# A change to a kernel

A Trainium2 kernel in raw Bass. Each change is traced through the code before it is run; then its result is given, and at the end why.

## The inputs

From the reference program:

~~~python
kernel_name = 'mk_conv_seq_d1_conv_nchw256_r2_31b3e3'
_drawn_inputs = setup_inputs
def setup_inputs(seed: int=0):
    np.random.seed(seed)
    _w = jnp.asarray
    def _rec_inputs():
        import jax
        import jax.numpy as jnp
        _gk = jax.random.key(seed)
        x = 7.22e-05 + 1 * jax.random.normal(jax.random.fold_in(_gk, 1), (8, 128, 32, 32), jnp.float32)
        return x
    x = _rec_inputs()
    def _L0_conv_setup():
        import jax, jax.numpy as jnp
        import numpy as np
        BN_EPS = 1e-05
        key = jax.random.key(seed)
        ks = jax.random.split(key, 8)
        B, C, H, W = (8, 128, 32, 32)
        Ci = 64
        s_in = 1.0 / np.sqrt(C)
        s_int = 1.0 / np.sqrt(Ci)
        return {'x': jax.random.normal(ks[0], (B, C, H, W), jnp.float32), 'w_g': jax.random.normal(ks[1], (Ci, C), jnp.float32) * s_in, 'b_g': jnp.zeros((Ci,), jnp.float32), 'w_theta': jax.random.normal(ks[2], (Ci, C), jnp.float32) * s_in, 'b_theta': jnp.zeros((Ci,), jnp.float32), 'w_phi': jax.random.normal(ks[3], (Ci, C), jnp.float32) * s_in, 'b_phi': jnp.zeros((Ci,), jnp.float32), 'w_out': jax.random.normal(ks[4], (C, Ci), jnp.float32) * s_int, 'b_out': jnp.zeros((C,), jnp.float32), 'bn_gamma': jnp.ones((C,), jnp.float32), 'bn_beta': jnp.zeros((C,), jnp.float32), 'bn_mean': jnp.zeros((C,), jnp.float32), 'bn_var': jnp.ones((C,), jnp.float32)}
    _L0_conv_all = _L0_conv_setup()
    _L0_conv_in = {k: v for k, v in _L0_conv_all.items() if k in ('w_g', 'b_g', 'w_theta', 'b_theta', 'w_phi', 'b_phi', 'w_out', 'b_out', 'bn_gamma', 'bn_beta', 'bn_mean', 'bn_var')}
    del _L0_conv_all
    return {'x': x, 'L0_conv_w_g': _L0_conv_in['w_g'], 'L0_conv_b_g': _L0_conv_in['b_g'], 'L0_conv_w_theta': _L0_conv_in['w_theta'], 'L0_conv_b_theta': _L0_conv_in['b_theta'], 'L0_conv_w_phi': _L0_conv_in['w_phi'], 'L0_conv_b_phi': _L0_conv_in['b_phi'], 'L0_conv_w_out': _L0_conv_in['w_out'], 'L0_conv_b_out': _L0_conv_in['b_out'], 'L0_conv_bn_gamma': _L0_conv_in['bn_gamma'], 'L0_conv_bn_beta': _L0_conv_in['bn_beta'], 'L0_conv_bn_mean': _L0_conv_in['bn_mean'], 'L0_conv_bn_var': _L0_conv_in['bn_var']}
def setup_inputs(seed=0):
    import zlib
    import numpy as np
    out = dict(_drawn_inputs(seed))
    spreads = {'L0_conv_b_g': (0.0, 0.1),
     'L0_conv_b_theta': (0.0, 0.1),
     'L0_conv_b_phi': (0.0, 0.1),
     'L0_conv_b_out': (0.0, 0.1),
     'L0_conv_bn_gamma': (1.0, 0.2),
     'L0_conv_bn_beta': (0.0, 0.1),
     'L0_conv_bn_mean': (0.0, 0.1),
     'L0_conv_bn_var': (1.0, 0.2)}
    factors = {}
    for name, (base, spread) in spreads.items():
        noise = np.random.default_rng([zlib.crc32(name.encode()), seed]).standard_normal(out[name].shape)
        drawn = base * np.exp(spread * noise) if base else spread * noise
        out[name] = jnp.asarray(drawn.astype(out[name].dtype))
    for name, factor in factors.items():
        out[name] = (out[name] * factor).astype(out[name].dtype)
    return out
~~~

## The kernel

This version passes the check below. Lines that stand in the diff are not repeated here, as marked.

~~~python
# ... lines 1 to 4 stand in the diff
    F32 = mybir.dt.float32
    F32R = mybir.dt.float32r
    F16 = mybir.dt.float16
    ALU = mybir.AluOpType
    ACT = mybir.ActivationFunctionType
    AX = mybir.AxisListType
    B, C, H, W = x.shape
    N = H * W
    CI = w_g_t.shape[1]
    P = 128
    BANK = 512
    EPS = 1e-5
    PROB_SCALE = 2.0 ** 15
    G_TOP = 2.0 ** 14
    G_LEAST = 1e-30
    MT = N // P
    TILES = B * MT
    HALF_TILES = BANK // P
# ... lines 23 to 30 stand in the diff
    with ExitStack() as ctx:
        def sbuf(name, shape, dt):
            return ctx.enter_context(nc.sbuf_tensor(name, shape, dt))
        def psum(name, shape, dt=F32):
# ... lines 35 to 47 stand in the diff
        hi = sbuf("hi", [P, N], F32R)
        lo = sbuf("lo", [P, N], F32R)
        theta_hl = [sbuf(f"theta_hl{i}", [P, N], F32R) for i in range(2)]
        phi_hh = [sbuf(f"phi_hh{i}", [P, N], F32R) for i in range(2)]
        phi_ll = [sbuf(f"phi_ll{i}", [P, N], F32R) for i in range(2)]
        g_raw = sbuf("g_raw", [P, MT, CI], F32)
        g_scaled = sbuf("g_scaled", [P, MT, CI], F32)
        g_parts = [sbuf(f"g_parts{i}", [P, MT, 2 * CI], F16) for i in range(2)]
        g_peak = sbuf("g_peak", [P, 2], F32)
# ... lines 57 to 78 stand in the diff
        ident_ready = sem("ident_ready")
        bn_step = sem("bn_step")
# ... lines 81 to 86 stand in the diff
        lo_ready = sem("lo_ready")
        g_ready = sem("g_ready")
        g_out = sem("g_out")
        g_peak_ready = sem("g_peak_ready")
        g_peak_everywhere = sem("g_peak_everywhere")
        g_unit_ready = sem("g_unit_ready")
        g_factor_ready = sem("g_factor_ready")
        g_hi_ready = sem("g_hi_ready")
        g_scaled_ready = sem("g_scaled_ready")
        g_split = sem("g_split")
        resid_ready = sem("resid_ready")
        scores_ready = sem("scores_ready")
        max_ready = sem("max_ready")
        probs_ready = sem("probs_ready")
        flipped = sem("flipped")
        pt_hi_ready = sem("pt_hi_ready")
# ... lines 103 to 111 stand in the diff
        block = ctx.enter_context(nc.Block())
        def tile_at(it, k):
            return it * STEPS + k
        def half_at(it, k):
            return it * (STEPS // HALF_TILES) + k // HALF_TILES
        def image_at(it, k):
            return it * (STEPS // MT) + k // MT
        def exists(index, count):
            return not isinstance(index, int) or 0 <= index < count
        def wait(eng, semaphore, value):
            if not isinstance(value, int) or value > 0:
                eng.wait_ge(semaphore, value)
        def run_steps(eng, step):
            for k in range(MT):
                step(0, k)
            with eng.Fori(0, B // 2 - 1) as it:
                for k in range(MT, MT + STEPS):
                    step(it, k)
            for k in range(MT, STEPS + LAG):
# ... lines 131 to 143 stand in the diff
                    return
                part = (k // HALF_TILES) % PER_IMAGE
                ring = (k // MT) % 2
                sp.wait_ge(result_ready, h + 1)
                cols = slice(part * BANK, (part + 1) * BANK)
                dst = out_v[:, image_at(it, k), cols] if isinstance(h, int) else \
                    out_v[:, bass.ds(image_at(it, k), 1), cols]
                sp.dma_start(dst, resid[ring][:, cols]).then_inc(stored[ring], 16)
            def restack(target, to, source, start, r):
                sp.dma_start(target[to:to + CI, :].bitcast(F32),
# ... lines 154 to 175 stand in the diff
                image(it, 0)
# ... lines 177 to 184 stand in the diff
        def _(pool):
            nc.gpsimd.memset(ident[:, :], 0.0).then_inc(ident_zero, 1)
# ... lines 187 to 253 stand in the diff
                    slot, ring = (k - 2) % HALF_TILES, (k - 2) // HALF_TILES % 2
                    if slot == 0:
                        wait(act, y_ready, half_at(it, k - 2) - 1)
                    for c in range(2):
                        act.wait_ge(flipped, 2 * t + c + 1)
                        nc.scalar.activation(
                            pt_hi[ring][:, c * HALF_TILES:(c + 1) * HALF_TILES, slot * P:(slot + 1) * P],
                            ps_flip[c][:, :].rearrange("p (a n) -> p a n", n=P),
                            ACT.Copy, scale=PROB_SCALE).then_inc(pt_hi_ready, 1)
# ... lines 263 to 278 stand in the diff
            nc.vector.tensor_tensor(INV, GAMMA, RSTD, ALU.mult).then_inc(bn_step, 1)
            dve.wait_ge(bn_step, 3)
            nc.vector.tensor_tensor(MEAN_INV, MEAN, INV, ALU.mult).then_inc(bn_step, 1)
            dve.wait_ge(bn_step, 4)
# ... lines 283 to 288 stand in the diff
                dve.wait_ge(scores_ready, t + 1)
# ... lines 290 to 310 stand in the diff
                    dve.wait_ge(conv_ready, h + 1)
                    dve.wait_ge(resid_ready, image_at(it, k - 11) + 1)
# ... lines 313 to 330 stand in the diff
                    dve.wait_ge(g_peak_everywhere, image + 1)
                    nc.vector.tensor_scalar(out=g_unit[:, r:r + 1], in0=g_peak_all[:, r:r + 1],
                                            scalar1=G_LEAST, scalar2=1.0 / G_TOP,
# ... lines 334 to 339 stand in the diff
                    for c in range(2):
                        where = (slice(None), slice(c * HALF_TILES, (c + 1) * HALF_TILES),
                                 slice(slot * P, (slot + 1) * P))
                        dve.wait_ge(pt_hi_ready, 2 * t + c + 1)
                        nc.vector.scalar_tensor_tensor(
                            out=pt_lo[ring][where], in0=ps_flip[c][:, :].rearrange("p (a n) -> p a n", n=P),
                            scalar=PROB_SCALE, in1=pt_hi[ring][where],
                            op0=ALU.mult, op1=ALU.subtract).then_inc(pt_lo_ready, 1)
                t = tile_at(it, k + 1)
                if exists(t, TILES):
                    row_maximum(t, k + 1)
# ... lines 351 to 360 stand in the diff
                                            wg[:, :], start=True, stop=True)
# ... lines 362 to 370 stand in the diff
                        cc = slice(c * BANK, (c + 1) * BANK)
# ... lines 372 to 387 stand in the diff
                h, quarter = half_at(it, k - 6), (k - 6) % HALF_TILES
                if exists(h, HALVES):
                    ring, g = (k - 6) // HALF_TILES % 2, g_parts[(k - 6) // MT % 2]
                    if quarter == 0:
# ... lines 392 to 398 stand in the diff
                    for side in range(2):
                        m = 2 * quarter + side
                        last = nc.tensor.matmul(ps_y[side * CI:(side + 1) * CI, :], g[:, m, 0:CI],
                                                pt_lo[ring][:, m, :], start=False, stop=(m >= MT - 2),
# ... lines 403 to 459 stand in the diff
    import concourse.bacc as bacc
    import numpy as np
    from concourse import mybir
# ... lines 463 to 475 stand in the diff
            for name, a in arrays.items()]
    shape = arrays["x_in_dram"].shape
    out = nc.dram_tensor("out_dram", shape, mybir.dt.float32, kind="ExternalOutput").ap()
    build_nonlocal_attention(nc, *args, out)
    return run_bass_kernel_spmd(nc, [arrays], core_ids=[0]).results[0]["out_dram"]
~~~

## The check

Each version is built for the chip and then run in the instruction-level simulator with its race detector on. The run must end, and the outputs must be finite and agree with the reference within bounds. A version can fail by a data race, a semaphore race, a deadlock, NaN or inf, wrong values, a read of memory that it has not written, or a refusal by the build. The simulator fills memory that was never written with NaN and refuses most reads of bytes that still belong to an earlier tile.

## Change 1, to the kernel above

~~~diff
--- before.py
+++ after.py
@@ -1,4 +1,4 @@
-def build_nonlocal_attention(nc, x, w_qk_t, w_g_t, w_out_t, channel_vectors, out):
+def build_nonlocal_attention(nc, x, w_tp_t, w_g_t, w_out_t, channel_vectors, out):
     from contextlib import ExitStack
     import concourse.bass as bass
     from concourse import mybir
@@ -23,8 +23,10 @@
     HALVES = TILES // HALF_TILES
     PER_IMAGE = N // BANK
     STEPS = 2 * MT
-    LAG = 12
+    LAG = 8
     STACKS = 6
+    PROB_RING = 4
+    WARM_UP = 8
     assert (C, CI, MT, PER_IMAGE, HALF_TILES) == (P, P // 2, 8, 2, 4) and B % 2 == 0
     x_v = x.rearrange("b c h w -> c b (h w)")
     out_v = out.rearrange("b c h w -> c b (h w)")
@@ -35,13 +37,13 @@
             return ctx.enter_context(nc.psum_tensor(name, shape, dt))
         def sem(name):
             return ctx.enter_context(nc.semaphore(name))
-        wqk = sbuf("wqk", [P, P], F32)
+        w_tp = sbuf("w_tp", [P, 4 * CI], F32)
         wg = sbuf("wg", [P, CI], F32)
         wout = sbuf("wout", [P, C + 1], F32)
-        vec = sbuf("vec", [P, 6], F32)
+        vec = sbuf("vec", [P, 8], F32)
         ident = sbuf("ident", [P, P], F32)
         bn = sbuf("bn", [P, 8], F32)
-        BIAS_QK, B_OUT, GAMMA, BETA, MEAN, VAR = (vec[:, i:i + 1] for i in range(6))
+        BIAS_TP, BIAS_TT, BIAS_PP, B_OUT, GAMMA, BETA, MEAN, VAR = (vec[:, i:i + 1] for i in range(8))
         VAR_EPS, STD, RSTD, INV, MEAN_INV, BETA_SHIFT, BIAS_SUM, SHIFT = (bn[:, i:i + 1] for i in range(8))
         x_in = [sbuf(f"x_in{i}", [P, N], F32) for i in range(2)]
         qk = sbuf("qk", [P, N], F32)
@@ -57,22 +59,24 @@
         g_peak_all = sbuf("g_peak_all", [P, 2], F32)
         g_unit = sbuf("g_unit", [P, 2], F32)
         g_factor = sbuf("g_factor", [P, 2], F32)
+        y_unit = sbuf("y_unit", [P, 2], F32)
         resid = [sbuf(f"resid{i}", [P, N], F32) for i in range(2)]
-        probs = [sbuf(f"probs{i}", [P, N], F32) for i in range(2)]
+        probs = [sbuf(f"probs{i}", [P, N], F32) for i in range(PROB_RING)]
         neg_max = sbuf("neg_max", [P, STEPS], F32)
         row_sum = sbuf("row_sum", [P, STEPS], F32)
         inv_sum = sbuf("inv_sum", [P, STEPS], F32)
-        row_scale = sbuf("row_scale", [P, STEPS], F32)
         pt_hi = [sbuf(f"pt_hi{i}", [P, MT, BANK], F16) for i in range(2)]
         pt_lo = [sbuf(f"pt_lo{i}", [P, MT, BANK], F16) for i in range(2)]
-        scale_row = sbuf("scale_row", [P, BANK], F32)
         y_norm = sbuf("y_norm", [P, BANK], F32)
         ps_scores = [psum(f"ps_scores{i}", [P, N]) for i in range(2)]
         ps_flip = [psum(f"ps_flip{i}", [P, BANK]) for i in range(2)]
         ps_y = psum("ps_y", [P, BANK])
         ps_misc = psum("ps_misc", [P, BANK])
-        weights_in = sem("weights_in")
-        x_arrived = [sem(f"x_arrived{i}") for i in range(2)]
+        w_tp_in = sem("w_tp_in")
+        w_g_in = sem("w_g_in")
+        w_out_in = sem("w_out_in")
+        vectors_in = sem("vectors_in")
+        x_arrived = [[sem(f"x_arrived{i}{c}") for c in range(PER_IMAGE)] for i in range(2)]
         stacked = [sem(f"stacked{i}") for i in range(2)]
         stored = [sem(f"stored{i}") for i in range(2)]
         ident_zero = sem("ident_zero")
@@ -81,6 +85,9 @@
         bn_std = sem("bn_std")
         g_bias_ready = sem("g_bias_ready")
         shift_ready = sem("shift_ready")
+        first_proj = sem("first_proj")
+        first_hi = sem("first_hi")
+        first_lo = sem("first_lo")
         proj_ready = sem("proj_ready")
         proj_out = sem("proj_out")
         hi_ready = sem("hi_ready")
@@ -103,9 +110,8 @@
         pt_lo_ready = sem("pt_lo_ready")
         y_ready = sem("y_ready")
         inv_sum_ready = sem("inv_sum_ready")
-        row_scale_ready = sem("row_scale_ready")
-        spread_ready = sem("spread_ready")
-        spread_out = sem("spread_out")
+        probs_scaled = sem("probs_scaled")
+        y_unit_ready = sem("y_unit_ready")
         y_scaled = sem("y_scaled")
         conv_ready = sem("conv_ready")
         result_ready = sem("result_ready")
@@ -131,13 +137,16 @@
                 step(B // 2 - 1, k)
         @block.sync
         def _(sp):
-            sp.dma_start(x_in[0][:, :], x_v[:, 0, :]).then_inc(x_arrived[0], 16)
-            sp.dma_start(wqk[:, :], w_qk_t).then_inc(weights_in, 16)
-            sp.dma_start(wg[:, :], w_g_t).then_inc(weights_in, 16)
-            sp.dma_start(wout[0:CI, :], w_out_t).then_inc(weights_in, 16)
-            sp.dma_start(wout[CI:P, :], w_out_t).then_inc(weights_in, 16)
-            sp.dma_start(vec[:, :], channel_vectors).then_inc(weights_in, 16)
-            sp.dma_start(x_in[1][:, :], x_v[:, 1, :]).then_inc(x_arrived[1], 16)
+            def load_x(b, r):
+                for c in range(PER_IMAGE):
+                    cols = slice(c * BANK, (c + 1) * BANK)
+                    src = x_v[:, b, cols] if isinstance(b, int) else x_v[:, bass.ds(b, 1), cols]
+                    sp.dma_start(x_in[r][:, cols], src).then_inc(x_arrived[r][c], 16)
+            load_x(0, 0)
+            sp.dma_start(wg[:, :], w_g_t).then_inc(w_g_in, 16)
+            sp.dma_start(wout[0:CI, :], w_out_t).then_inc(w_out_in, 16)
+            sp.dma_start(wout[CI:P, :], w_out_t).then_inc(w_out_in, 16)
+            load_x(1, 1)
             def store(it, k):
                 h = half_at(it, k)
                 if not exists(h, HALVES):
@@ -154,22 +163,23 @@
                              source[start:start + CI, :].bitcast(F32)).then_inc(stacked[r], 16)
             def image(it, k):
                 b, r = image_at(it, k), (k // MT) % 2
-                store(it, k - 2 * MT)
-                sp.wait_ge(hi_ready, b + 1)
-                restack(theta_hl[r], 0, hi, 0, r)
-                restack(phi_hh[r], 0, hi, CI, r)
-                restack(phi_hh[r], CI, hi, CI, r)
-                sp.wait_ge(lo_ready, b + 1)
-                restack(theta_hl[r], CI, lo, 0, r)
-                restack(phi_ll[r], 0, lo, CI, r)
-                restack(phi_ll[r], CI, lo, CI, r)
                 store(it, k - 2 * MT + HALF_TILES)
+                if exists(b + 1, B):
+                    sp.wait_ge(hi_ready, b + 1)
+                    restack(theta_hl[1 - r], 0, hi, 0, 1 - r)
+                    restack(phi_hh[1 - r], 0, hi, CI, 1 - r)
+                    restack(phi_hh[1 - r], CI, hi, CI, 1 - r)
+                store(it, k - MT)
+                if exists(b + 1, B):
+                    sp.wait_ge(lo_ready, 2 * b + 2)
+                    restack(theta_hl[1 - r], CI, lo, 0, 1 - r)
+                    restack(phi_ll[1 - r], 0, lo, CI, 1 - r)
+                    restack(phi_ll[1 - r], CI, lo, CI, 1 - r)
                 if exists(b + 2, B):
-                    sp.wait_ge(proj_ready, 2 * b + 2)
+                    wait(sp, proj_ready, 2 * b)
                     sp.wait_ge(g_ready, b + 1)
                     sp.wait_ge(resid_ready, b + 1)
-                    src = x_v[:, b + 2, :] if isinstance(b, int) else x_v[:, bass.ds(b + 2, 1), :]
-                    sp.dma_start(x_in[r][:, :], src).then_inc(x_arrived[r], 16)
+                    load_x(b + 2, r)
             image(0, 0)
             image(0, MT)
             with sp.Fori(1, B // 2 - 1) as it:
@@ -177,8 +187,9 @@
                 image(it, MT)
             image(B // 2 - 1, 0)
             image(B // 2 - 1, MT)
-            for k in range(0, STEPS, HALF_TILES):
-                store(B // 2 - 1, k)
+            store(B // 2, -2 * MT + HALF_TILES)
+            store(B // 2, -MT)
+            store(B // 2, -MT + HALF_TILES)
             for r in range(2):
                 sp.wait_ge(stored[r], 16 * HALVES // 2)
         @block.gpsimd
@@ -187,67 +198,94 @@
             pool.wait_ge(ident_zero, 1)
             nc.gpsimd.affine_select(out=ident[:, :], in_=ident[:, :], compare_op=ALU.not_equal, fill=1.0,
                                     base=0, pattern=[[-1, P]], channel_multiplier=1).then_inc(ident_ready, 1)
-            def image(b):
-                r = b % 2
-                pool.wait_ge(proj_out, 2 * b + 2)
-                wait(pool, scores_ready, (b - 1) * MT)
-                if b >= 1:
-                    pool.wait_ge(stacked[1 - r], 16 * STACKS * ((b + 1) // 2))
-                nc.gpsimd.tensor_scalar(out=hi[:, :], in0=qk[:, :], scalar1=1.0, scalar2=0.0,
-                                        op0=ALU.mult, op1=ALU.add).then_inc(hi_ready, 1)
-                pool.wait_ge(hi_ready, b + 1)
-                nc.gpsimd.tensor_tensor(lo[:, :], qk[:, :], hi[:, :].bitcast(F32),
-                                        ALU.subtract).then_inc(lo_ready, 1)
-                pool.wait_ge(g_peak_ready, b + 1)
+            def hold(semaphore, value):
+                if value > 0:
+                    pool.wait_ge(semaphore, value)
+            def step(it, k):
+                b, j, r = image_at(it, k), k % MT, k // MT % 2
+                t = tile_at(it, k - 1)
+                if exists(t, TILES):
+                    p = probs[(k - 1) % PROB_RING]
+                    at = (k - 1) % STEPS
+                    hold(inv_sum_ready, t + 1)
+                    nc.gpsimd.tensor_scalar(out=p[:, :], in0=p[:, :], scalar1=inv_sum[:, at:at + 1],
+                                            scalar2=1.0, op0=ALU.mult, op1=ALU.mult).then_inc(probs_scaled, 1)
+                if j == 0 and exists(b, B):
+                    hold(y_ready, (b - 1) * PER_IMAGE)
+                    hold(g_factor_ready, b + 1)
+                    nc.gpsimd.tensor_scalar(out=g_parts[r][:, :, 0:CI], in0=g_raw[:, :, :],
+                                            scalar1=g_factor[:, r:r + 1], scalar2=1.0,
+                                            op0=ALU.mult, op1=ALU.mult).then_inc(g_hi_ready, 1)
+                    nc.gpsimd.tensor_scalar(out=g_scaled[:, :, :], in0=g_raw[:, :, :],
+                                            scalar1=g_factor[:, r:r + 1], scalar2=1.0,
+                                            op0=ALU.mult, op1=ALU.mult).then_inc(g_scaled_ready, 1)
+                if j == 1 and exists(b, B):
+                    hold(g_hi_ready, b + 1)
+                    hold(g_scaled_ready, b + 1)
+                    nc.gpsimd.tensor_tensor(g_parts[r][:, :, CI:2 * CI], g_scaled[:, :, :],
+                                            g_parts[r][:, :, 0:CI], ALU.subtract).then_inc(g_split, 1)
+                if j == 2 and exists(b + 1, B):
+                    hold(proj_out, 2 * b + 2)
+                    if exists(b - 1, B) or not isinstance(b, int):
+                        hold(stacked[r], it * 16 * STACKS + 16 * STACKS * ((k // MT + 1) // 2))
+                    nc.gpsimd.tensor_scalar(out=hi[:, :], in0=qk[:, :], scalar1=1.0, scalar2=0.0,
+                                            op0=ALU.mult, op1=ALU.add).then_inc(hi_ready, 1)
+                if j in (3, 4) and exists(b + 1, B):
+                    cols = slice((j - 3) * BANK, (j - 2) * BANK)
+                    hold(hi_ready, b + 1)
+                    nc.gpsimd.tensor_tensor(lo[:, cols], qk[:, cols], hi[:, cols].bitcast(F32),
+                                            ALU.subtract).then_inc(lo_ready, 1)
+                if j == 5 and exists(b, B):
+                    hold(shift_ready, 1)
+                    for c in range(PER_IMAGE):
+                        hold(x_arrived[r][c], it * 16 + 16 * (k // STEPS + 1))
+                    hold(stored[r], it * 16 * PER_IMAGE + 16 * PER_IMAGE * (k // STEPS))
+                    nc.gpsimd.tensor_scalar(out=resid[r][:, :], in0=x_in[r][:, :], scalar1=SHIFT, scalar2=1.0,
+                                            op0=ALU.add, op1=ALU.mult).then_inc(resid_ready, 1)
+                if j == 7 and exists(b + 1, B):
+                    spread_peak(b + 1, 1 - r)
+            def spread_peak(b, r):
+                hold(g_peak_ready, b + 1)
                 nc.gpsimd.partition_all_reduce(g_peak_all[:, r:r + 1], g_peak[:, r:r + 1], P,
                                                bass.bass_isa.ReduceOp.max).then_inc(g_peak_everywhere, 1)
-                pool.wait_ge(g_factor_ready, b + 1)
-                wait(pool, y_ready, (b - 1) * PER_IMAGE)
-                nc.gpsimd.tensor_scalar(out=g_parts[r][:, :, 0:CI], in0=g_raw[:, :, :],
-                                        scalar1=g_factor[:, r:r + 1], scalar2=1.0,
-                                        op0=ALU.mult, op1=ALU.mult).then_inc(g_hi_ready, 1)
-                nc.gpsimd.tensor_scalar(out=g_scaled[:, :, :], in0=g_raw[:, :, :],
-                                        scalar1=g_factor[:, r:r + 1], scalar2=1.0,
-                                        op0=ALU.mult, op1=ALU.mult).then_inc(g_scaled_ready, 1)
-                pool.wait_ge(g_hi_ready, b + 1)
-                pool.wait_ge(g_scaled_ready, b + 1)
-                nc.gpsimd.tensor_tensor(g_parts[r][:, :, CI:2 * CI], g_scaled[:, :, :],
-                                        g_parts[r][:, :, 0:CI], ALU.subtract).then_inc(g_split, 1)
-                pool.wait_ge(shift_ready, 1)
-                pool.wait_ge(x_arrived[r], 16 * (b // 2 + 1))
-                wait(pool, stored[r], 16 * PER_IMAGE * (b // 2))
-                nc.gpsimd.tensor_scalar(out=resid[r][:, :], in0=x_in[r][:, :], scalar1=SHIFT, scalar2=1.0,
-                                        op0=ALU.add, op1=ALU.mult).then_inc(resid_ready, 1)
-            for b in range(B):
-                image(b)
+            spread_peak(0, 0)
+            for k in range(TILES + LAG):
+                step(0, k)
         @block.scalar
         def _(act):
-            def evacuate_projection(b, c, source):
-                act.wait_ge(proj_ready, 2 * b + c + 1)
-                wait(act, lo_ready, b)
-                nc.scalar.activation(qk[:, c * BANK:(c + 1) * BANK], source[:, :], ACT.Identity,
-                                     bias=BIAS_QK).then_inc(proj_out, 1)
             def evacuate_g(b, source):
                 act.wait_ge(g_ready, b + 1)
                 wait(act, g_split, b)
                 nc.scalar.activation(g_raw[:, :, :].rearrange("p t c -> p (t c)"), source[:, :],
                                      ACT.Copy).then_inc(g_out, 1)
+            act.dma_start(w_tp[:, :], w_tp_t).then_inc(w_tp_in, 16)
+            act.dma_start(vec[:, :], channel_vectors).then_inc(vectors_in, 16)
             act.wait_ge(bn_step, 1)
             nc.scalar.activation(STD, VAR_EPS, ACT.Sqrt).then_inc(bn_std, 1)
-            act.wait_ge(weights_in, 80)
-            evacuate_projection(0, 0, ps_misc)
-            evacuate_projection(0, 1, ps_y)
+            for n, (target, bias) in enumerate(((theta_hl[0], BIAS_TT), (phi_hh[0], BIAS_PP))):
+                for c in range(PER_IMAGE):
+                    cols = slice(c * BANK, (c + 1) * BANK)
+                    act.wait_ge(first_proj, PER_IMAGE * n + c + 1)
+                    nc.scalar.activation(target[:, cols], ps_scores[n][:, cols], ACT.Identity,
+                                         bias=bias).then_inc(first_hi, 1)
             evacuate_g(0, ps_flip[0])
             def step(it, k):
                 image, j = image_at(it, k), k % MT
-                h = half_at(it, k - 9)
-                if j % HALF_TILES == 1 and exists(h, HALVES):
-                    act.wait_ge(spread_ready, h + 1)
-                    wait(act, y_scaled, h)
-                    nc.scalar.activation(scale_row[:, :], ps_misc[:, :], ACT.Copy).then_inc(spread_out, 1)
-                if j in (2, 4) and exists(image + 1, B):
-                    evacuate_projection(image + 1, j // 2 - 1, ps_misc)
-                if j == 6 and exists(image + 1, B):
+                if j in (1, 2) and exists(image + 1, B):
+                    c = j - 1
+                    act.wait_ge(proj_ready, 2 * image + c + 1)
+                    wait(act, lo_ready, 2 * image)
+                    nc.scalar.activation(qk[:, c * BANK:(c + 1) * BANK], ps_misc[:, :], ACT.Identity,
+                                         bias=BIAS_TP).then_inc(proj_out, 1)
+                h = half_at(it, k - 10)
+                if j % HALF_TILES == 2 and exists(h, HALVES):
+                    r = (k - 10) // MT % 2
+                    act.wait_ge(y_ready, h + 1)
+                    act.wait_ge(y_unit_ready, image_at(it, k - 10) + 1)
+                    wait(act, conv_ready, h)
+                    nc.scalar.activation(y_norm[:, :], ps_y[:, :], ACT.Copy,
+                                         scale=y_unit[:, r:r + 1]).then_inc(y_scaled, 1)
+                if j == 5 and exists(image + 1, B):
                     evacuate_g(image + 1, ps_misc)
                 t = tile_at(it, k - 2)
                 if exists(t, TILES):
@@ -263,16 +301,24 @@
                 t = tile_at(it, k)
                 if exists(t, TILES):
                     act.wait_ge(max_ready, t + 1)
-                    wait(act, flipped, 2 * t - 2)
-                    nc.scalar.activation(probs[k % 2][:, :], ps_scores[k % 2][:, :], ACT.Exp,
+                    wait(act, flipped, 2 * (t - PROB_RING) + 2)
+                    nc.scalar.activation(probs[k % PROB_RING][:, :], ps_scores[k % 2][:, :], ACT.Exp,
                                          bias=neg_max[:, k % STEPS:k % STEPS + 1],
                                          accum_out=row_sum[:, k % STEPS:k % STEPS + 1]).then_inc(probs_ready, 1)
             run_steps(act, step)
         @block.vector
         def _(dve):
-            dve.wait_ge(weights_in, 80)
+            dve.wait_ge(vectors_in, 16)
             nc.vector.tensor_scalar(out=VAR_EPS, in0=VAR, scalar1=EPS, scalar2=None,
                                     op0=ALU.add).then_inc(bn_step, 1)
+            for n, (high, target, bias, rows) in enumerate(((theta_hl[0], theta_hl[0], BIAS_TT, slice(CI, P)),
+                                                            (phi_hh[0], phi_ll[0], BIAS_PP, slice(0, P)))):
+                for c in range(PER_IMAGE):
+                    cols = slice(c * BANK, (c + 1) * BANK)
+                    dve.wait_ge(first_hi, PER_IMAGE * n + c + 1)
+                    nc.vector.scalar_tensor_tensor(out=target[rows, cols], in0=ps_scores[n][rows, cols],
+                                                   scalar=bias[rows, :], in1=high[rows, cols].bitcast(F32),
+                                                   op0=ALU.add, op1=ALU.subtract).then_inc(first_lo, 1)
             dve.wait_ge(bn_std, 1)
             nc.vector.reciprocal(RSTD, STD).then_inc(bn_step, 1)
             dve.wait_ge(bn_step, 2)
@@ -283,6 +329,7 @@
             nc.vector.tensor_tensor(BETA_SHIFT, BETA, MEAN_INV, ALU.subtract).then_inc(bn_step, 1)
             def peak_of_g(b, r):
                 dve.wait_ge(g_out, b + 1)
+                wait(dve, g_peak_everywhere, b - 1)
                 nc.vector.tensor_reduce(out=g_peak[:, r:r + 1], in_=g_raw[:, :, :], op=ALU.max, axis=AX.XY,
                                         apply_absolute_value=True).then_inc(g_peak_ready, 1)
             def row_maximum(t, k):
@@ -290,21 +337,19 @@
                 nc.vector.tensor_reduce(out=neg_max[:, k % STEPS:k % STEPS + 1], in_=ps_scores[k % 2][:, :],
                                         op=ALU.max, axis=AX.X, negate=True).then_inc(max_ready, 1)
             peak_of_g(0, 0)
+            row_maximum(0, 0)
             dve.wait_ge(g_bias_ready, 1)
             nc.vector.tensor_tensor(BIAS_SUM, ps_flip[1][:, 0:1], B_OUT, ALU.add).then_inc(bn_step, 1)
             dve.wait_ge(bn_step, 6)
             nc.vector.scalar_tensor_tensor(out=SHIFT, in0=BIAS_SUM, scalar=INV, in1=BETA_SHIFT,
                                            op0=ALU.mult, op1=ALU.add).then_inc(shift_ready, 1)
-            row_maximum(0, 0)
             def step(it, k):
                 image, j = image_at(it, k), k % MT
-                h = half_at(it, k - 10)
-                if j % HALF_TILES == 2 and exists(h, HALVES):
-                    dve.wait_ge(y_ready, h + 1)
-                    dve.wait_ge(spread_out, h + 1)
-                    wait(dve, conv_ready, h)
-                    nc.vector.tensor_tensor(y_norm[:, :], ps_y[:, :], scale_row[:, :],
-                                            ALU.mult).then_inc(y_scaled, 1)
+                t = tile_at(it, k - 1)
+                if exists(t, TILES):
+                    at = (k - 1) % STEPS
+                    dve.wait_ge(probs_ready, t + 1)
+                    nc.vector.reciprocal(inv_sum[:, at:at + 1], row_sum[:, at:at + 1]).then_inc(inv_sum_ready, 1)
                 h = half_at(it, k - 11)
                 if j % HALF_TILES == 3 and exists(h, HALVES):
                     ring, part = (k - 11) // MT % 2, (k - 11) // HALF_TILES % PER_IMAGE
@@ -313,18 +358,7 @@
                     half = resid[ring][:, part * BANK:(part + 1) * BANK]
                     nc.vector.scalar_tensor_tensor(out=half, in0=ps_misc[:, :], scalar=INV, in1=half,
                                                    op0=ALU.mult, op1=ALU.add).then_inc(result_ready, 1)
-                h = half_at(it, k - 7)
-                if j % HALF_TILES == 3 and exists(h, HALVES):
-                    at = (k - 7) % STEPS
-                    cols = slice(at, at + HALF_TILES)
-                    ring = (k - 7) // MT % 2
-                    dve.wait_ge(probs_ready, HALF_TILES * h + HALF_TILES)
-                    nc.vector.reciprocal(inv_sum[:, cols], row_sum[:, cols]).then_inc(inv_sum_ready, 1)
-                    dve.wait_ge(inv_sum_ready, h + 1)
-                    nc.vector.tensor_scalar(out=row_scale[:, cols], in0=inv_sum[:, cols],
-                                            scalar1=g_unit[:, ring:ring + 1], scalar2=1.0 / PROB_SCALE,
-                                            op0=ALU.mult, op1=ALU.mult).then_inc(row_scale_ready, 1)
-                if j == 7 and exists(image + 1, B):
+                if j == 6 and exists(image + 1, B):
                     peak_of_g(image + 1, (k // MT + 1) % 2)
                 if j == 0 and exists(image, B):
                     r = k // MT % 2
@@ -334,6 +368,10 @@
                                             op0=ALU.max, op1=ALU.mult).then_inc(g_unit_ready, 1)
                     dve.wait_ge(g_unit_ready, image + 1)
                     nc.vector.reciprocal(g_factor[:, r:r + 1], g_unit[:, r:r + 1]).then_inc(g_factor_ready, 1)
+                    wait(dve, y_scaled, PER_IMAGE * (image - 1))
+                    nc.vector.tensor_scalar(out=y_unit[:, r:r + 1], in0=g_unit[:, r:r + 1],
+                                            scalar1=1.0 / PROB_SCALE, scalar2=None,
+                                            op0=ALU.mult).then_inc(y_unit_ready, 1)
                 t = tile_at(it, k - 2)
                 if exists(t, TILES):
                     slot, ring = (k - 2) % HALF_TILES, (k - 2) // HALF_TILES % 2
@@ -351,10 +389,10 @@
             run_steps(dve, step)
         @block.tensor
         def _(pe):
-            def project(b, c, r, arrived, target):
-                pe.wait_ge(x_arrived[r], arrived)
-                nc.tensor.matmul(target[:, :], wqk[:, :], x_in[r][:, c * BANK:(c + 1) * BANK],
-                                 start=True, stop=True).then_inc(proj_ready, 1)
+            def project(weights, c, r, arrived, target, done):
+                pe.wait_ge(x_arrived[r][c], arrived)
+                nc.tensor.matmul(target, weights, x_in[r][:, c * BANK:(c + 1) * BANK],
+                                 start=True, stop=True).then_inc(done, 1)
             def project_g(r, target):
                 for m in range(MT):
                     last = nc.tensor.matmul(target[:, m * CI:(m + 1) * CI], x_in[r][:, m * P:(m + 1) * P],
@@ -362,9 +400,8 @@
                 last.then_inc(g_ready, 1)
             def scores(t, it, k):
                 r, cols = k // MT % 2, slice(k % MT * P, (k % MT + 1) * P)
-                if k % MT == 0:
-                    turns = image_at(it, k) // 2 + 1 if isinstance(t, int) else it + (k // STEPS + 1)
-                    pe.wait_ge(stacked[r], turns * 16 * STACKS)
+                if k % MT == 0 and not (isinstance(t, int) and t == 0):
+                    pe.wait_ge(stacked[r], it * 16 * STACKS + 16 * STACKS * ((k // MT + 1) // 2))
                 wait(pe, probs_ready, t - 1)
                 for n, phi in enumerate((phi_hh[r], phi_ll[r])):
                     for c in range(PER_IMAGE):
@@ -372,16 +409,36 @@
                         last = nc.tensor.matmul(ps_scores[k % 2][:, cc], theta_hl[r][:, cols], phi[:, cc],
                                                 start=(n == 0), stop=(n == 1))
                 last.then_inc(scores_ready, 1)
-            pe.wait_ge(weights_in, 80)
-            project(0, 0, 0, 16, ps_misc)
-            project(0, 1, 0, 16, ps_y)
+            pe.wait_ge(ident_ready, 1)
+            for _ in range(WARM_UP):
+                nc.tensor.matmul(ps_y[:, 0:P], ident[:, :], ident[:, :], start=True, stop=True)
+            pe.wait_ge(w_tp_in, 16)
+            for n in range(2):
+                for c in range(PER_IMAGE):
+                    project(w_tp[:, 2 * CI * n:2 * CI * (n + 1)], c, 0, 16,
+                            ps_scores[n][:, c * BANK:(c + 1) * BANK], first_proj)
+            pe.wait_ge(w_g_in, 16)
             project_g(0, ps_flip[0])
+            pe.wait_ge(w_out_in, 32)
             nc.tensor.matmul(ps_flip[1][:, 0:1], wout[0:CI, 0:C], wout[0:CI, C:C + 1],
                              start=True, stop=True).then_inc(g_bias_ready, 1)
+            pe.wait_ge(first_lo, 2 * PER_IMAGE)
             scores(0, 0, 0)
-            pe.wait_ge(ident_ready, 1)
             def step(it, k):
                 image, j = image_at(it, k), k % MT
+                t = tile_at(it, k - 2)
+                if exists(t, TILES):
+                    pe.wait_ge(probs_scaled, t + 1)
+                    for c in range(2):
+                        if isinstance(t, int) and t == 0:
+                            pe.wait_ge(*((g_out, 1), (shift_ready, 1))[c])
+                        wait(pe, pt_lo_ready, 2 * t + c - 1)
+                        for a in range(HALF_TILES):
+                            m = c * HALF_TILES + a
+                            last = nc.tensor.transpose(ps_flip[c][:, a * P:(a + 1) * P],
+                                                       probs[(k - 2) % PROB_RING][:, m * P:(m + 1) * P],
+                                                       ident[:, :])
+                        last.then_inc(flipped, 1)
                 t = tile_at(it, k + 1)
                 if exists(t, TILES):
                     scores(t, it, k + 1)
@@ -392,7 +449,6 @@
                         pe.wait_ge(pt_lo_ready, 2 * HALF_TILES * h + 2 * HALF_TILES)
                         pe.wait_ge(g_split, image_at(it, k - 6) + 1)
                         wait(pe, y_scaled, h)
-                        wait(pe, proj_out, 2)
                     for m in (2 * quarter, 2 * quarter + 1):
                         nc.tensor.matmul(ps_y[:, :], g[:, m, :], pt_hi[ring][:, m, :],
                                          start=(m == 0), stop=False, skip_group_check=True)
@@ -403,57 +459,27 @@
                                                 skip_group_check=True)
                     if quarter == HALF_TILES - 1:
                         last.then_inc(y_ready, 1)
-                t = tile_at(it, k - 1)
-                if exists(t, TILES):
-                    pe.wait_ge(probs_ready, t + 1)
-                    for c in range(2):
-                        if isinstance(t, int) and t == 0:
-                            pe.wait_ge(*((g_out, 1), (shift_ready, 1))[c])
-                        wait(pe, pt_lo_ready, 2 * t + c - 1)
-                        for a in range(HALF_TILES):
-                            m = c * HALF_TILES + a
-                            last = nc.tensor.transpose(ps_flip[c][:, a * P:(a + 1) * P],
-                                                       probs[(k - 1) % 2][:, m * P:(m + 1) * P], ident[:, :])
-                        last.then_inc(flipped, 1)
                 more = exists(image + 1, B)
-                if j % HALF_TILES == 0:
-                    h = half_at(it, k - 8)
-                    if exists(h, HALVES):
-                        at = (k - 8) % STEPS
-                        pe.wait_ge(row_scale_ready, h + 1)
-                        wait(pe, result_ready, h)
-                        if more and j == 4:
-                            pe.wait_ge(proj_out, 2 * image + 4)
-                        for a in range(HALF_TILES):
-                            last = nc.tensor.transpose(
-                                ps_misc[:, a * P:(a + 1) * P],
-                                row_scale[:, at + a:at + a + 1].broadcast_to([P, P]), ident[:, :])
-                        last.then_inc(spread_ready, 1)
-                if j % HALF_TILES == 2:
-                    h = half_at(it, k - 10)
-                    if exists(h, HALVES):
-                        pe.wait_ge(y_scaled, h + 1)
-                        if more and j == 2:
-                            pe.wait_ge(proj_out, 2 * image + 3)
-                        if more and j == 6:
-                            pe.wait_ge(g_out, image + 2)
-                        nc.tensor.matmul(ps_misc[:, :], wout[:, 0:C], y_norm[:, :],
-                                         start=True, stop=True).then_inc(conv_ready, 1)
-                if j in (1, 3, 5) and more:
-                    r = (k // MT + 1) % 2
-                    arrived = 16 * ((image + 1) // 2 + 1) if isinstance(image, int) else \
-                        it * 16 + 16 * ((k // MT + 1) // 2 + 1)
-                    if j == 1:
-                        wait(pe, spread_out, 2 * image - 1)
-                        project(image + 1, 0, r, arrived, ps_misc)
-                    if j == 3:
-                        wait(pe, result_ready, 2 * image - 1)
-                        wait(pe, proj_out, 2 * image + 3)
-                        project(image + 1, 1, r, arrived, ps_misc)
-                    if j == 5:
-                        wait(pe, spread_out, 2 * image)
-                        wait(pe, proj_out, 2 * image + 4)
-                        project_g(r, ps_misc)
+                if j in (0, 1) and more:
+                    if j == 0:
+                        wait(pe, result_ready, 2 * image - 2)
+                    else:
+                        pe.wait_ge(proj_out, 2 * image + 1)
+                    project(w_tp[:, CI:3 * CI], j, (k // MT + 1) % 2, it * 16 + 16 * ((k // MT + 1) // 2 + 1),
+                            ps_misc[:, :], proj_ready)
+                h = half_at(it, k - 10)
+                if j % HALF_TILES == 2 and exists(h, HALVES):
+                    pe.wait_ge(y_scaled, h + 1)
+                    if more and j == 2:
+                        pe.wait_ge(proj_out, 2 * image + 2)
+                    if more and j == 6:
+                        pe.wait_ge(g_out, image + 2)
+                    nc.tensor.matmul(ps_misc[:, :], wout[:, 0:C], y_norm[:, :],
+                                     start=True, stop=True).then_inc(conv_ready, 1)
+                if j == 4 and more:
+                    wait(pe, proj_out, 2 * image + 2)
+                    wait(pe, result_ready, 2 * image - 1)
+                    project_g((k // MT + 1) % 2, ps_misc)
             run_steps(pe, step)
 def kernel(x, L0_conv_w_g, L0_conv_b_g, L0_conv_w_theta, L0_conv_b_theta, L0_conv_w_phi, L0_conv_b_phi,
            L0_conv_w_out, L0_conv_b_out, L0_conv_bn_gamma, L0_conv_bn_beta, L0_conv_bn_mean, L0_conv_bn_var):
@@ -463,13 +489,16 @@
     from concourse.bass_utils import run_bass_kernel_spmd
     def rows(*parts):
         return np.ascontiguousarray(np.stack([np.asarray(p) for p in parts], axis=1))
-    w_qk_t = np.ascontiguousarray(np.concatenate([L0_conv_w_theta, L0_conv_w_phi]).T)
+    theta, phi = np.asarray(L0_conv_w_theta), np.asarray(L0_conv_w_phi)
+    w_tp_t = np.ascontiguousarray(np.concatenate([theta, theta, phi, phi]).T)
     w_g_t = np.ascontiguousarray(np.asarray(L0_conv_w_g).T)
     w_out_t = np.ascontiguousarray(np.concatenate([np.asarray(L0_conv_w_out).T,
                                                    np.asarray(L0_conv_b_g)[:, None]], axis=1))
-    vectors = rows(np.concatenate([L0_conv_b_theta, L0_conv_b_phi]), L0_conv_b_out, L0_conv_bn_gamma,
+    b_theta, b_phi = np.asarray(L0_conv_b_theta), np.asarray(L0_conv_b_phi)
+    vectors = rows(np.concatenate([b_theta, b_phi]), np.concatenate([b_theta, b_theta]),
+                   np.concatenate([b_phi, b_phi]), L0_conv_b_out, L0_conv_bn_gamma,
                    L0_conv_bn_beta, L0_conv_bn_mean, L0_conv_bn_var)
-    arrays = {"x_in_dram": np.ascontiguousarray(x), "w_qk_t_dram": w_qk_t, "w_g_t_dram": w_g_t,
+    arrays = {"x_in_dram": np.ascontiguousarray(x), "w_tp_t_dram": w_tp_t, "w_g_t_dram": w_g_t,
               "w_out_t_dram": w_out_t, "vectors_dram": vectors}
     nc = bacc.Bacc("TRN2", target_bir_lowering=False, num_devices=1)
     args = [nc.dram_tensor(name, a.shape, mybir.dt.from_np(a.dtype), kind="ExternalInput").ap()
~~~

### Trace

1. Diff, in order.
- Argument `w_qk_t` becomes `w_tp_t`. LAG 12→8; PROB_RING and WARM_UP are new.
- `w_tp` is [128,256] and `vec` has 8 columns. `row_scale` and `scale_row` go, `y_unit` comes, `probs` becomes a ring of 4.
- Load semaphores are split; `x_arrived` is per ring and half. `first_*`, `probs_scaled` and `y_unit_ready` are new; the spread semaphores are gone.
- SP: halved x loads, restack shifted to image b+1, store order changed.
- Pool: unrolled steps, now scaling probs by `inv_sum`.
- ACT: two loads, first hi, qk and y evacuation. DVE: first lo, per-tile reciprocal, y_unit.
- PE: warm-up, first projection in `ps_scores`, transposes at k-2, spreads removed, conv and projections reordered in `ps_misc`.
- Host: weight and vector layouts.

2. Constants: MT=8, STEPS=16, 64 tiles, 16 halves. `run_steps` does 0..7, the loop does 8..55, and the tail with it=3 does 56..71. Half 15 finishes its y at step 69, conv at 70, result at 71, so LAG 8 reaches everything. In loop trips k≥8, so k-6 is at least 2. At k=10, k-10=0, so no nonexistent half is touched.

3. First image. Is the stack layout right? `w_tp` columns are theta, theta, phi, phi. `w_tp[:,0:128]` goes to ps_scores[0] and 128:256 to ps_scores[1], one bank per c. ACT writes theta_hl[0] on all rows and phi_hh[0] on all rows; DVE then writes theta_hl[0] rows 64:128 and phi_ll[0] all rows as ps+bias−high. The result is [hi;lo], [hi;hi], [lo;lo]. DVE's operands start together at partition 64 or 0. Later images use `w_tp[:, CI:3 * CI]` = theta|phi, matching BIAS_TP. The host vector order matches the eight names.

4. First-image order. ACT waits first_proj 1..4, DVE waits first_hi 1..4, and PE waits `first_lo, 2 * PER_IMAGE` = 4 before scores(0). Each bank has a single user at a time. BIAS_TT is read by ACT after `bn_step` 1, which follows DVE's vectors_in wait. bn_step runs 1..5, then BIAS_SUM makes 6, the awaited value. Two wout DMAs share one semaphore, but only the full 32 is waited for. No cycle: DVE asks bn_std, which ACT gives before first_hi.

5. Stacks for image b+1. Could SP overwrite theta_hl while image b-1 is still being scored? Pool's hi for b+1 sits at step 8b+2, after `hold(inv_sum_ready, t + 1)` with t=8b+1. That implies scores_ready 8b+2, past image b-1's last. The counts for `stacked[r]`: image 1→96, image 2→96, image 3→192. PE asks at k=8: 96, k=16: 96, k=24: 192. Pool's 96*((b+1)//2) agrees, so hi and lo have no late reader.

6. Probs ring. exp of tile t waits flipped 2(t-4)+2, i.e. both transposes of t-4. Pool scales in place after inv_sum_ready t+1, which follows probs_ready; PE waits probs_scaled t+1. inv_sum and row_sum recur after 16 tiles, inside that same chain. ps_flip is released by pt_lo_ready 2t+c-1. Scaled probabilities are at most 1, so 2^15 times them fits fp16; y then needs only g_unit/2^15, which is `y_unit`.

7. g path. g_parts waits y_ready 2(b-1). g_scaled of b is rewritten only after g_factor b+1, which needs g_out b+1, which needs ACT's `wait(act, g_split, b)`. g_peak waits g_peak_everywhere b-1. y_unit waits y_scaled 2(image-1). All hold.

8. SP. load_x(b+2) waits proj_ready 2b, g_ready b+1 and resid_ready b+1, which covers all readers; for b=0 g_ready covers first_proj through PE's in-order matmuls. Stores: image(7) gives halves 11 and 12, and the tail calls give 16-3=13, 14 and 15, with ring 0, 1, 1 and part 1, 0, 1. resid of image b waits stored 32*(b//2), half 2b-3 being issued at image b's start. No cycle.

9. `ps_misc`, one bank: PE writes at j=0,1,4 (projections) and j=2,6 (conv); ACT reads projections, DVE reads conv at steps 4h+11. Project j=0 waits result 2·image-2, j=1 waits proj_out, j=4 waits result 2·image-1. At step 8 result_ready is 0: does g's evacuation at ACT step 5 precede it? PE's transposes of tile 6 wait pt_lo_ready 12, so pt_hi of tile 5 from ACT step 7; covered.

10. Conv waits only `y_scaled, h + 1`, plus proj_out or g_out when `more`. The removed spread block had carried `wait(pe, result_ready, h)`. Who now orders conv(h) after DVE's read of conv(h-1)? While `more` holds, the projections between do. In the tail, without `more`:
- h=12, step 58: the transpose of tile 56 waits for pt_lo of tile 55, DVE step 57; result(11) is DVE step 55. Ordered.
- h=13, step 62: pt_lo of tile 59, DVE step 61; result(12) is step 59. Ordered.
- h=14, step 66: no transpose, but y quarter 0 of half 15 waits pt_lo_ready 128, from DVE step 65; result(13) is step 63. Ordered.
- h=15, step 70: tile 68 does not exist; quarters 1..3 at steps 67..69 wait for nothing; `more` is false.

11. Follow h=15 through every chain. PE waits y_scaled 16. ACT gives it after y_ready 16 (PE), y_unit_ready 8 (DVE step 56) and conv_ready 15 (PE). ACT's steps 67..69 have no waits on DVE. DVE's result(14) at step 67 waits conv_ready 15, reads `ps_misc[:, :]` and increments result_ready to 15; only SP waits on that, and PE never waits on SP afterwards. So `matmul(ps_misc[:, :], wout[:, 0:C], y_norm[:, :])` for half 15 is unordered with that read. It is the same bank and all quadrants, which the Trainium skill's PSUM page calls a collision hazard to be guarded by a semaphore per bank. By time, the three y quarters leave DVE about two microseconds, so the numbers may survive, but nothing orders the pair.

12. Remaining. The warm-up writes ps_y from PE only, and later y matmuls are PE too. `y_norm` rewrite waits conv_ready h. ps_y reuse waits y_scaled h. SBUF grows by several KiB on a total far below the limit. Operands in PSUM belong to PE, ACT and DVE only.

13. Weighing: no deadlock, no unwritten read and no wrong formula were found. The one open pair is the last conv's write of ps_misc against DVE's read of conv 14, absent from any wait chain on every schedule. A detector that follows semaphore order should report it; one that only looks at overlap in time may miss it. The forecast is a data race.

Verdict before the run: it fails with a data race (chance of passing: 27 in 100).

### Result

The version failed with a data race.

~~~text
PsumBankConflict: PSUM bank conflict (core 0): PE WRITE(ps_misc) and the earlier DVE READ(ps_misc) both use PSUM bank 7, partitions 0-31, and nothing orders them: the earlier instruction is DVE instruction #314 and engine PE is only synchronized with DVE instructions through #313.
Prior Instruction I-1492 : DVE TensorScalarPtr wait:S[resid_ready]>=8 out=[dt.float32@resid1_set:[[1024, 128], [1, 512]]] in=[dt.float32@ps_misc_set:[[512, 128], [1, 512]], dt.float32@bn_set+3:[[8, 128], [1, 1]], dt.float32@resid1_set:[[1024, 128], [1, 512]]] op0=AluOpType.mult reverse0=False op1=AluOpType.add reverse1=False apply_transpose=False is_tensor_scalar_addr=False is_scalar_tensor_tensor=True is_tensor_tensor_scan=False negate_second_output=False  update:S[result_ready]++1
Current Instruction I-2430 :  PE Matmult wait:S[y_scaled]>=16 out=[dt.float32@ps_misc_set:[[512, 128], [1, 512]]] in=[dt.float32@y_norm_set:[[512, 128], [1, 512]], dt.float32@wout_set:[[129, 128], [1, 128]]] start_tensor_calc=True stop_tensor_calc=True tile_size=(128, 128) tile_position=(0, 0)  update:S[conv_ready]++1
~~~

## Trying a fix

Steps 10 and 11 found it. PE instruction I-2430, holding only `y_scaled` 16, is the conv of half 15; DVE I-1492 is `result(14)`, reading `ps_misc`. A repair needs `result_ready` at least `h` before the conv, replacing the wait lost with the spread block.

~~~diff
--- before.py
+++ after.py
@@ -471,4 +471,5 @@
                 if j % HALF_TILES == 2 and exists(h, HALVES):
                     pe.wait_ge(y_scaled, h + 1)
+                    wait(pe, result_ready, h)
                     if more and j == 2:
                         pe.wait_ge(proj_out, 2 * image + 2)
~~~

Before conv h, PE now waits until DVE has read convs 0 to h-1, so half 15 needs 15 results. `result(h-1)` sits at DVE step 4h+7 and needs conv h-1 from PE step 4h+6, while the new wait sits at PE step 4h+10, so no cycle arises. Half 0 asks for zero. The failed run stopped at the last conv, so only the final result, the stores and the output comparison are untested; their counts and formulas recount correctly. Chance of passing: 92 in 100.

The patched version passed the check.

The patched version passed, so in the simulator the race is gone and no second fault shows; it was not run on a chip. The patch cures it: only half 15 gets new order, since earlier convs were already ordered. It gives up that conv's freedom to start before DVE's read ends. A wait before ACT's `y_norm` copy would also serve. "the stores" are not all "untested": `resid_ready` 8 already needed twelve stored halves.

## Why change 1 failed

The deciding rule, in the message and on the Trainium skill's PSUM page, is that two engines on one bank and quadrant need an order. Before the change, each spread block stood behind `wait(pe, result_ready, h)`, ahead of conv h in PE's order, in the tail too. On a chip an overlap would raise a collision error and could give DVE wrong data; the three y quarters and ACT's copy between probably keep the two apart, and no run on a chip shows it.

The trace in hindsight. Step 11 decided it by naming the pair and the missing chain. Step 10 had cleared halves 12 to 14 correctly: DVE steps 57, 61 and 65 follow the reads at 55, 59 and 63. Step 11's "about two microseconds" is an estimate that no run tests. The failure alone left the end of the program open, since the run stopped there. The patched version's pass supports steps 3 to 9 in the simulator. Nothing rested on left-out lines.

To carry over. When a block that carried a wait on a PSUM bank's last reader is removed, recheck every remaining writer of that bank, above all in the drain steps, where guards under a condition such as `more` and the incidental chains through other tiles have ended.
